# A change to a kernel

A Trainium2 kernel in raw Bass. Each change is traced through the code before it is run; then its result is given, and at the end why.

## The inputs

From the reference program:

~~~python
kernel_name = 'mk_seq_postln_d1_jaxref_r8_ddb7d6'
~~~

The reference program's inputs, by name, type and shape:

~~~text
L0_attn_x: float32 [2, 1024, 128]
L0_attn_norm_m_w: float32 [128]
L0_attn_in_proj_w: float32 [512, 128]
L0_attn_conv_w: float32 [256, 1, 4]
L0_attn_conv_b: float32 [256]
L0_attn_x_proj_w: float32 [33, 256]
L0_attn_dt_w: float32 [256, 1]
L0_attn_dt_b: float32 [256]
L0_attn_A_log: float32 [256, 16]
L0_attn_D_skip: float32 [256]
L0_attn_out_proj_w: float32 [128, 256]
L0_attn_norm_attn_w: float32 [128]
L0_attn_q_w: float32 [128, 128]
L0_attn_k_w: float32 [64, 128]
L0_attn_v_w: float32 [64, 128]
L0_attn_o_w: float32 [128, 128]
L0_attn_norm_ffn_w: float32 [128]
L0_attn_gate_w: float32 [341, 128]
L0_attn_up_w: float32 [341, 128]
L0_attn_down_w: float32 [128, 341]
L0_ffn_w1: float32 [128, 512]
L0_ffn_b1: float32 [512]
L0_ffn_w2: float32 [512, 128]
L0_ffn_b2: float32 [128]
~~~

## The kernel

This version passes the check below. Parts that the changes do not touch are left out, as marked.

~~~python
import concourse.bass as bass
from concourse import mybir
from contextlib import ExitStack
BATCH, SEQ, D = 2, 1024, 128
DI, NSTATE, DCONV = 256, 16, 4
HEADS, KV, HD = 4, 2, 32
FFN, MLP = 341, 512
CT = 512
NC = SEQ // CT
NH = DI // 128
NS, DS = 4, 32
NG, DG = NSTATE // NS, DI // DS
QT = SEQ // 128
FM = [128, 128, FFN - 256]
MM = MLP // 128
# ... lines 16 to 21 left out
def offsets(cols):
    at, out = 0, {}
# ... lines 24 to 27 left out
W_AT, W_ALL = offsets(W_COLS)
C_AT, C_ALL = offsets(C_COLS)
W_FIRST = W_AT["out"][0]
SIGNALS = {
    "a_ready": 1, "nega_ready": 1, "square_ready": 8, "meansq_ready": 8, "log_ready": 8, "rstd_ready": 8, "xn_ready": 2,
    "inproj_ready": 8, "tanh_ready": 8, "gated_ready": 8,
    "dtraw_ready": 2, "bcraw_ready": 2, "bc1_ready": 2, "bcrest_ready": 2, "bc2_ready": 2, "bcparts_ready": 2,
    "dtpre_ready": 4, "abs_ready": 2, "expabs_ready": 2, "log1p_ready": 2,
    "u_ready": 2, "resid_ready": 2, "relulog_ready": 2, "delta_ready": 2, "du0_ready": 1, "du1_ready": 1,
# ... lines 37 to 43 stand in the diff
    "maxrow_b_stored": 2, "scorest_ready": 48, "probs_ready": 48, "pv_ready": 12, "logden_ready": 2,
# ... lines 45 to 51 stand in the diff
def build(nc, x, wts, cst, convw, b2, out):
    fp32, bf16 = mybir.dt.float32, mybir.dt.bfloat16
    ALU, ACT, AX = mybir.AluOpType, mybir.ActivationFunctionType, mybir.AxisListType
    LN_EXP = "natural_log_exp_and_others"
    ctx = ExitStack()
    with ctx:
        def sb(name, shape, dt=fp32):
            return ctx.enter_context(nc.sbuf_tensor(name, shape, dt))
# ... lines 60 to 63 left out
        def W(name, a=0, b=None):
            at, n = W_AT[name]
            return w_sb[:, at + a:at + (n if b is None else b)]
# ... lines 67 to 73 stand in the diff
        wdt_sb = sb("wdt_sb", [128, NH, 128])
        wout_sb = sb("wout_sb", [128, NH, D])
        wq_sb = sb("wq_sb", [128, D])
        wk_sb = sb("wk_sb", [128, HEADS, HD])
        wv_sb = sb("wv_sb", [128, KV * HD])
# ... lines 79 to 88 left out
        x_sb = sb("x_sb", [128, SEQ])
# ... lines 90 to 102 left out
        NDEC, NDRV, NST, NHC = 6, 4, 12, 4
        decay_sb = sb("decay_sb", [128, NDEC, CT])
        drive_sb = sb("drive_sb", [128, NDRV, CT])
        state_sb = sb("state_sb", [128, NST, CT])
        hc_sb = sb("hc_sb", [128, NHC, CT])
        y_sb = dt_sb
# ... lines 109 to 115 left out
        h1_sb = zs_sb[:, 0, :, :].rearrange("p a t -> p (a t)")
        xn2_sb = e_sb[:, 0, :, :].rearrange("p a t -> p (a t)")
        attn_sb = l_sb[:, 1, :, :].rearrange("p a t -> p (a t)")
        vt_sb = sb("vt_sb", [128, QT, KV * HD])
        crep_b = crep_sb[:, :, :, :].rearrange("p c g t -> p (c g t)").bitcast(bf16)
        part_sb = [crep_b[:, 2 * SEQ * n:2 * SEQ * (n + 1)].rearrange("p (w t) -> p w t", w=2) for n in range(3)]
        rest_sb = drive_sb[:, :, :].rearrange("p (c w) t -> p c w t", c=NC)
        state_b = state_sb[:, :, :].rearrange("p a t -> p (a t)").bitcast(bf16)
        qstack = state_b[:, 0:2 * HEADS * SEQ].rearrange("p (m h t) -> p m h t", m=2, h=HEADS)
# ... lines 125 to 131 stand in the diff
        rden_sb = rstd_sb
        h2_sb = du_sb[:, 0, :, :].rearrange("p a t -> p (a t)")
        swi_sb = brep_sb[:, :, 0:3, :]
        s_sb = delta_sb[:, 0, :, :]
        ln1_sb = delta_sb[:, 1, :, :]
        gelu_sb = crep_sb
        stats_sb = sb("stats_sb", [128, QT, 6])
# ... lines 139 to 141 left out
        rs2_sb = sb("rs2_sb", [128, QT])
        ps = ctx.enter_context(nc.psum_tensor("ps", [128, 8 * CT], fp32))
        def bank(k, a=0, b=CT, rows=slice(0, 128)):
            return ps[rows, k * CT + a:k * CT + b]
        DU_BANK = [2, 6]
        XPROJ_BANK = [4, 6]
        B_BANK, C_BANK = [2, 0, 6, 6], [4, 4, 6, 6]
# ... lines 149 to 155 stand in the diff
        x_loaded = sem("x_loaded")
        out_free = sem("out_free")
        setup_dve = sem("setup_dve")
        setup_pool = sem("setup_pool")
        S = {name: sem(name) for name in SIGNALS}
        def twice(tile):
            return tile.rearrange("p (w t) -> p w t", w=1).to_broadcast([128, 2, CT])
        def turns(b):
            def wait(eng, name, k):
                eng.wait_ge(S[name], b * SIGNALS[name] + k)
            return wait
        def stack_target(u):
            c, m, pair = stack_unit(u)
            at = slice(c * CT, (c + 1) * CT)
            return kstack[0:96, m, :, at] if pair == 0 else qstack[0:96, m, 2 * pair - 2:2 * pair, at]
# ... lines 171 to 173 left out
        def _(sp):
            sp.dma_start(x_sb[:, :], x[:, 0:SEQ]).then_inc(x_loaded, 16)
            sp.dma_start(c_sb[:, :], cst).then_inc(consts_loaded, 16)
# ... lines 177 to 188 stand in the diff
        @block.gpsimd
        def _(pool):
            nc.gpsimd.memset(xn_sb[:, 0:DCONV - 1], 0.0)
            nc.gpsimd.memset(eps_sb[:, 0:1], EPS_RMS)
            nc.gpsimd.memset(eps_sb[:, 1:2], EPS_LN).then_inc(setup_pool, 1)
# ... lines 194 to 203 left out
            for n, scale in ((0, 0.5), (1, 1.0)):
                last = nc.gpsimd.tensor_scalar(selbc_sb[:, 16 * n:16 * n + 16, :],
                                               C("sum")[:, 16 * n:16 * n + 16].rearrange("p (n a) -> p n a", a=1)
                                               .to_broadcast([128, 16, 32]), scale, 1.0, ALU.mult, ALU.mult)
            last.then_inc(setup_pool, 1)
# ... lines 209 to 221 left out
            nc.gpsimd.tensor_copy(identb[:, :], C("ident"))
            nc.gpsimd.tensor_copy(maskb[:, :], C("mask")).then_inc(setup_pool, 1)
            with pool.Fori(0, BATCH) as b:
                wait = turns(b)
# ... lines 226 to 228 left out
                for k in range(32):
# ... lines 230 to 238 left out
                    nc.gpsimd.tensor_tensor(hc_sb[:, slot:slot + 2, :], state_sb[:, st:st + 2, :],
                                            twice(crep_sb[:, c, ng, :]), ALU.mult).then_inc(S["hc_ready"], 1)
                for c in range(NC):
                    at = slice(c * CT, (c + 1) * CT)
# ... lines 243 to 248 stand in the diff
            def squares(src, k):
                nc.scalar.activation(sq_sb[:, k % 2, :], src, ACT.Square).then_inc(S["square_ready"], 1)
            def rstd(wait, k, eps):
                wait(act, "meansq_ready", k + 1)
                nc.scalar.activation(log_sb[:, k % 2, :], bank(MEANSQ[k]), ACT.Ln,
                                     bias=eps_sb[:, eps:eps + 1]).then_inc(S["log_ready"], 1)
# ... lines 255 to 268 stand in the diff
                act.wait_ge(setup_dve, N_SETUP_DVE)
                def tanh_x(u):
                    wait(act, "inproj_ready", u + 1)
                    half = u % 2
                    nc.scalar.activation(v_sb[:, u, :], bank(IN_BANK[u]), ACT.Identity, bias=W("cb", half, half + 1))
# ... lines 274 to 279 left out
                def bc_part1(c):
                    wait(act, "bcraw_ready", c + 1)
                    nc.scalar.activation(bc1_sb[0:96, c, :], bank(XPROJ_BANK[c], rows=slice(0, 96)),
                                         ACT.Copy).then_inc(S["bc1_ready"], 1)
                def bc_part2(c):
                    wait(act, "bcrest_ready", c + 1)
                    nc.scalar.activation(bc2_sb[0:96, c, :], bcrest_sb[0:96, c, :],
                                         ACT.Copy).then_inc(S["bc2_ready"], 1)
# ... lines 288 to 322 left out
                act.wait_ge(out_free, 16 * b + 16)
                wait(act, "nega_ready", 1)
                for i in range(64):
# ... lines 326 to 331 left out
                    nc.scalar.activation(decay_sb[:, i % NDEC, :], bank(s), ACT.Exp,
                                         scale=nega_sb[:, col:col + 1]).then_inc(S["decay_ready"], 1)
# ... lines 334 to 340 left out
                        store_c1(3)
                    if i == 9:
# ... lines 343 to 368 stand in the diff
                                         banks(0, 2, rows=slice(96, 98)), ACT.Copy).then_inc(S["maxrow_a_stored"], 1)
                def exponential(v):
# ... lines 371 to 376 left out
                def inverse_sum(c):
                    wait(act, "pv_ready", 4 if c == 0 else 12)
                    nc.scalar.activation(log_sb[:, c, :], bank(7), ACT.Ln).then_inc(S["logden_ready"], 1)
# ... lines 380 to 390 left out
                for c in range(NC):
                    wait(act, "h2_ready", c + 1)
                    squares(h2_sb[:, c * CT:(c + 1) * CT], 4 + c)
                    rstd(wait, 4 + c, 0)
                act.preload_act_table_set("exp_and_others")
                for u in range(6):
                    rows = slice(0, FM[u % 3])
# ... lines 398 to 403 left out
                for c in range(NC):
                    wait(act, "centered_ready", c + 1)
                    squares(bank(4 + c), 6 + c)
                for c in range(NC):
                    rstd(wait, 6 + c, 1)
                for u in range(8):
                    m = u % MM
                    wait(act, "mlp_ready", u + 1)
# ... lines 412 to 417 stand in the diff
                wait(act, "logvar_ready", 1)
                nc.scalar.activation(rs2_sb[:, :], lv_sb[:, :], ACT.Exp,
                                     scale=-0.5).then_inc(S["rstd2_ready"], 1)
        @block.vector
        def _(dve):
            nc.vector.memset(kstack[96:98, 0, :, :], 1.0)
            dve.wait_ge(loaded, 32)
            nc.vector.tensor_scalar(win_sb[:, :], W("in"), W("nm"), None, ALU.mult).then_inc(setup_dve, 1)
            nc.vector.tensor_scalar(cbh_sb[:, :], W("cb"), 0.5, None, ALU.mult).then_inc(setup_dve, 1)
            dve.wait_ge(setup_dve, 2)
            for j in range(DCONV):
# ... lines 429 to 442 stand in the diff
                    nc.vector.scalar_tensor_tensor(out=xs_sb[:, u // 2, u % 2, :], in0=th_sb[:, u, :], scalar=1.0,
                                                   in1=v_sb[:, u, :], op0=ALU.add,
                                                   op1=ALU.mult).then_inc(S["gated_ready"], 1)
                def gate_z(u):
                    wait(dve, "tanh_ready", u + 1)
                    zs = zs_sb[:, u // 2 - 2, u % 2, :]
                    nc.vector.scalar_tensor_tensor(out=zs, in0=zs, scalar=1.0, in1=bank(IN_BANK[u]), op0=ALU.add,
                                                   op1=ALU.mult).then_inc(S["gated_ready"], 1)
                def dt(c):
                    wait(dve, "dtraw_ready", c + 1)
                    for h in range(NH):
                        nc.vector.tensor_scalar(dt_sb[:, c, h, :], bank(XPROJ_BANK[c] + 1), W("dtw", h, h + 1),
                                                W("dtb", h, h + 1), ALU.mult, ALU.add).then_inc(S["dtpre_ready"], 1)
                def bc_rest(c):
                    wait(dve, "bc1_ready", c + 1)
                    nc.vector.scalar_tensor_tensor(out=bcrest_sb[0:96, c, :], in0=bc1_sb[0:96, c, :],
                                                   scalar=C("less1")[0:96, :],
                                                   in1=bank(XPROJ_BANK[c], rows=slice(0, 96)), op0=ALU.mult,
                                                   op1=ALU.add).then_inc(S["bcrest_ready"], 1)
                def bc_parts(c):
                    wait(dve, "bc2_ready", c + 1)
                    nc.vector.scalar_tensor_tensor(out=bc_sb[0:96, c, :], in0=bc2_sb[0:96, c, :],
                                                   scalar=C("less2")[0:96, :], in1=bcrest_sb[0:96, c, :],
                                                   op0=ALU.mult, op1=ALU.add).then_inc(S["bcparts_ready"], 1)
                def store_c0(k):
                    wait(dve, "crep_ready", k + 1)
                    nc.vector.tensor_copy(crep_sb[:, 0, 2 * k:2 * k + 2, :],
                                          banks(C_BANK[k], 2)).then_inc(S["crep0_stored"], 1)
# ... lines 471 to 522 left out
                def finish_y(k):
                    h, c = k // NC, k % NC
                    wait(dve, "hc_summed", 32 * h + 8 * c + 24)
                    nc.vector.scalar_tensor_tensor(out=y_sb[:, c, h, :], in0=xs_sb[:, c, h, :],
                                                   scalar=dskh_sb[:, h:h + 1], in1=bank(4 + c), op0=ALU.mult,
                                                   op1=ALU.add).then_inc(S["yskip_ready"], 1)
                    wait(dve, "yskip_ready", k + 1)
                    nc.vector.tensor_tensor(y_sb[:, c, h, :], y_sb[:, c, h, :], zs_sb[:, c, h, :],
                                            ALU.mult).then_inc(S["y_ready"], 1)
                drive(0)
                for i in range(64):
# ... lines 534 to 536 left out
                    wait(dve, "decay_ready", i + 1)
                    if i % 2 == 0:
                        wait(dve, "drive_ready", i // 2 + 1)
# ... lines 540 to 545 left out
                    nc.vector.tensor_tensor_scan(state_sb[:, i % NST, :], decay_sb[:, i % NDEC, :],
                                                 drive_sb[:, i % NDRV, :], first,
                                                 ALU.mult, ALU.add).then_inc(S["state_ready"], 1)
# ... lines 549 to 551 left out
                        delta(1)
                    if i in (2, 8, 11):
# ... lines 554 to 582 stand in the diff
                    nc.vector.tensor_copy(maxpart_sb[:, c, :, 0], m).then_inc(S["maxpart_ready"], 1)
                    wait(dve, "maxpart_ready", 2 * c + 1)
# ... lines 585 to 587 left out
                    nc.vector.tensor_copy(qstack[96:98, 0, 2:4, c * CT:(c + 1) * CT],
                                          banks(2, 2, rows=slice(96, 98))).then_inc(S["maxrow_b_stored"], 1)
# ... lines 590 to 593 left out
                for n in range(QT * HEADS):
                    K = (n // HEADS + 1) * 128
# ... lines 596 to 601 stand in the diff
                weighted_values(1)
                for c in range(NC):
                    wait(dve, "oproj_ready", c + 1)
                    nc.vector.tensor_tensor(h2_sb[:, c * CT:(c + 1) * CT], h1_sb[:, c * CT:(c + 1) * CT], bank(c),
                                            ALU.add).then_inc(S["h2_ready"], 1)
                for c in range(NC):
                    wait(dve, "rstd_ready", 4 + c + 1)
                    nc.vector.tensor_tensor(xn2_sb[:, c * CT:(c + 1) * CT], h2_sb[:, c * CT:(c + 1) * CT],
                                            rstd_sb[:, c, :], ALU.mult).then_inc(S["xn3_ready"], 1)
                for u in range(6):
                    c, m = u // 3, u % 3
                    rows = slice(0, FM[m])
# ... lines 614 to 618 left out
                    nc.vector.tensor_tensor(swi_sb[rows, c, m, :], v_sb[rows, u % 4, :],
                                            bank(2 * (u % 2) + 1, rows=rows), ALU.mult).then_inc(S["swiglu_ready"], 1)
                for c in range(NC):
                    wait(dve, "down_ready", c + 1)
                    nc.vector.tensor_tensor(s_sb[:, c, :], h2_sb[:, c * CT:(c + 1) * CT], bank(6 + c),
                                            ALU.add).then_inc(S["h3_ready"], 1)
                    wait(dve, "h3_ready", c + 1)
                    nc.vector.tensor_tensor(s_sb[:, c, :], s_sb[:, c, :], x_sb[:, c * CT:(c + 1) * CT],
                                            ALU.add).then_inc(S["sum_ready"], 1)
                for c in range(NC):
                    wait(dve, "rstd_ready", 6 + c + 1)
                    nc.vector.tensor_tensor(ln1_sb[:, c, :], rstd_sb[:, c, :], bank(4 + c),
                                            ALU.mult).then_inc(S["ln1_ready"], 1)
                for t in range(QT):
                    wait(dve, "mlpout_ready", t // 4 + 1)
                    nc.vector.bn_stats(stats_sb[:, t, :], bank(6 + t // 4, (t % 4) * 128, (t % 4) * 128 + 128)
                                       ).then_inc(S["stats_ready"], 1)
                wait(dve, "stats_ready", QT)
# ... lines 637 to 642 stand in the diff
                for t in range(QT):
                    last = nc.vector.tensor_scalar(out_sb[:, t, :],
                                                   bank(6 + t // 4, (t % 4) * 128, (t % 4) * 128 + 128),
                                                   mv_sb[:, t, 0:1], rs2_sb[:, t:t + 1], ALU.subtract, ALU.mult)
                last.then_inc(S["out_ready"], 1)
        @block.tensor
        def _(pe):
            mm = nc.tensor.matmul
            def meansq(wait, k):
                wait(pe, "square_ready", k + 1)
# ... lines 653 to 663 stand in the diff
                    wait(pe, "xn_ready", c + 1)
                    if u == 4:
# ... lines 666 to 670 left out
                    if u < 4:
                        for j in range(DCONV):
                            last = mm(bank(IN_BANK[u]), wconv_sb[:, j, half * 128:(half + 1) * 128],
                                      xn_sb[:, c * CT + j:c * CT + j + CT], start=(j == 0), stop=(j == DCONV - 1))
                    else:
                        last = mm(bank(IN_BANK[u]), win_sb[:, DI + half * 128:DI + (half + 1) * 128],
                                  xn_sb[:, DCONV - 1 + c * CT:DCONV - 1 + (c + 1) * CT], start=True, stop=True)
                    last.then_inc(S["inproj_ready"], 1)
                def x_proj_dt(c):
                    wait(pe, "gated_ready", 2 * c + 2)
                    for h in range(NH):
                        last = mm(bank(XPROJ_BANK[c] + 1), wdt_sb[:, h, :], xs_sb[:, c, h, :], start=(h == 0),
                                  stop=(h == NH - 1))
                    last.then_inc(S["dtraw_ready"], 1)
                def x_proj_bc(c):
                    for h in range(NH):
                        last = mm(bank(XPROJ_BANK[c], rows=slice(0, 96)),
                                  wbc_sb[:, h, :, :].rearrange("p a n -> p (a n)"), xs_sb[:, c, h, :],
                                  start=(h == 0), stop=(h == NH - 1))
                    last.then_inc(S["bcraw_ready"], 1)
                def spread_b(k):
# ... lines 692 to 698 left out
                    for w in range(2):
                        n = 4 * (2 * (k % 2) + w)
                        last = mm(bank(B_BANK[k] + w), selbc_sb[0:96, n:n + 4, :].rearrange("p n r -> p (n r)"),
                                  bc_sb[0:96, c, :], start=True, stop=True)
                    last.then_inc(S["brep_ready"], 1)
                def spread_c(k):
# ... lines 705 to 711 left out
                    for w in range(2):
                        n = 16 + 4 * (2 * (k % 2) + w)
                        last = mm(bank(C_BANK[k] + w), selbc_sb[0:96, n:n + 4, :].rearrange("p n r -> p (n r)"),
                                  bc_sb[0:96, c, :], start=True, stop=True)
                    last.then_inc(S["crep_ready"], 1)
                for u in range(3):
                    in_proj(u)
                pe.wait_ge(setup_pool, 2)
# ... lines 720 to 728 left out
                def spread(q, k, src, ready):
                    pr, c, _, _ = scan_tile(8 * q)
                    for s in range(2):
                        h, j = (2 * pr + s) // 4, (2 * pr + s) % 4
# ... lines 733 to 738 stand in the diff
                wait(pe, "du0_ready", 1)
                spread(0, DU_BANK[0], du_sb, "durep_ready")
# ... lines 741 to 750 left out
                for i in range(64):
# ... lines 752 to 755 left out
                    if i == 2:
                        wait(pe, "decay_ready", 8)
                        spread(1, 0, delta_sb, "drep_ready")
                    if i == 4:
# ... lines 760 to 765 stand in the diff
                        wait(pe, "drive_ready", 4 * q)
                        spread(q + 1, DU_BANK[(q + 1) % 2], du_sb, "durep_ready")
                    if i % 8 == 0 and 1 < q < 8:
                        wait(pe, "decay_ready", 8 * q)
                        spread(q, 0, delta_sb, "drep_ready")
                    if pr == 2 and ng == 0 and s == 0:
                        wait(pe, "yskip_ready", c + 1)
# ... lines 773 to 812 stand in the diff
                        mm(bank(scores_bank(n) + k0 // CT, 0, k1 - k0), qstack[0:96, 0, h, i * 128:(i + 1) * 128],
                           kstack[0:96, 0, h // 2, k0:k1], start=True, stop=(k1 < K))
                    mm(bank(scores_bank(n) + k0 // CT, k1 - k0 - 128, k1 - k0), identb[:, :], maskb[:, :],
                       start=False, stop=True).then_inc(S["scores_ready"], 1)
                def max_rows(c):
                    wait(pe, "maxpart_ready", 2 * c + 2)
                    for h in range(HEADS):
                        for i in range(4):
                            last = mm(bank(h, i * 128, (i + 1) * 128, rows=slice(96, 98)),
                                      maxpart_sb[:, c, i * HEADS + h, :], identb[:, :], start=True, stop=True)
                    last.then_inc(S["maxrow_ready"], 1)
                def scores_t(v):
                    c, j, h, q0 = st_unit(v)
                    if v in (0, 16):
# ... lines 827 to 832 stand in the diff
                        wait(pe, "probs_ready", v - 5)
                    elif v >= 20:
                        wait(pe, "probs_ready", 16)
                    o = bank(st_bank(v), q0, CT)
                    at = slice(c * CT + q0, (c + 1) * CT)
                    mm(o, kstack[0:98, 0, h // 2, j * 128:(j + 1) * 128], qstack[0:98, 0, h, at], start=True,
                       stop=False)
                    last = mm(o, kstack[0:96, 1, h // 2, j * 128:(j + 1) * 128], qstack[0:96, 1, h, at], start=False,
                              stop=(j < 4 * c))
                    if j >= 4 * c:
                        last = mm(bank(st_bank(v), q0, q0 + 128), maskb[:, :], identb[:, :], start=False, stop=True)
                    last.then_inc(S["scorest_ready"], 1)
                def weighted(g):
# ... lines 846 to 849 left out
                    for k in (6, 7):
                        for h in range(HEADS):
                            kv = h // (HEADS // KV)
                            last = mm(bank(k, q0, CT, rows=slice(32 * h, 32 * h + 32)),
                                      vt_sb[:, j, kv * HD:(kv + 1) * HD] if k == 6 else C("ones")[:, 0:32],
                                      pt_sb[:, g % 2, h, q0:CT], start=(j == 0), stop=(j == 4 * c + 3))
                    last.then_inc(S["pv_ready"], 1)
                def stack(u):
# ... lines 858 to 865 stand in the diff
                        row = 64 * e if pair == 0 else 64 * (pair - 1) + 32 * e
                        rows = slice(row, row + 32)
                        for g, n in enumerate(parts[m]):
                            last = mm(bank(4 + 2 * (u % 2) + e, rows=slice(32 * g, 32 * g + 32)), identb[:, rows],
                                      part_sb[n][:, which, c * CT:(c + 1) * CT], start=True, stop=True)
# ... lines 871 to 880 stand in the diff
                    scores_t(v)
# ... lines 882 to 895 left out
                for c in range(NC):
                    meansq(wait, 4 + c)
                for u in range(6):
                    c, m = u // 3, u % 3
                    rows = slice(0, FM[m])
# ... lines 901 to 908 left out
                for c in range(NC):
                    for m in range(3):
                        wait(pe, "swiglu_ready", 3 * c + m + 1)
                        last = mm(bank(6 + c), wdown_sb[0:FM[m], m, :], swi_sb[0:FM[m], c, m, :], start=(m == 0),
                                  stop=(m == 2))
                    last.then_inc(S["down_ready"], 1)
                for c in range(NC):
                    wait(pe, "sum_ready", c + 1)
                    mm(bank(4 + c), C("center"), s_sb[:, c, :], start=True,
                       stop=True).then_inc(S["centered_ready"], 1)
                for c in range(NC):
                    meansq(wait, 6 + c)
                for u in range(8):
                    c, m = u // MM, u % MM
                    wait(pe, "ln1_ready", c + 1)
                    if u >= 4:
                        wait(pe, "gelu_ready", u - 3)
# ... lines 926 to 939 stand in the diff
def stack_unit(u):
    return u // 6, u // 3 % 2, u % 3
def stack_reader(u):
    return "stack_b_stored" if u == 1 else "stack_a_stored"
# ... lines 944 to 949 stand in the diff
def st_unit(v):
    c, g = (0, v // 4) if v < 16 else (1, v // 4 - 4)
    return c, g, v % 4, max(0, (g - 4 * c) * 128)
def kernel(**inputs):
    import numpy as np
# ... lines 955 to 975 left out
    consts = {
        "ident": eye, "center": eye - np.float32(1 / 128), "mean": np.full((128, 128), 1 / 128, np.float32),
        "selD": (p % 32 == q % 32).astype(np.float32),
        "sum": (p % 32 == np.arange(32)[None, :]).astype(np.float32),
        "mask": np.where(q > p, np.float32(-1e30), np.float32(0)),
        "ones": np.ones((128, 128), np.float32),
        "less1": -(p // 32 >= 1).astype(np.float32), "less2": -(p // 32 >= 2).astype(np.float32),
    }
# ... lines 984 to 990 stand in the diff
    out = nc.dram_tensor("out", (128, BATCH * QT, D), mybir.dt.float32, kind="ExternalOutput").ap()
    build(nc, *args, out)
    r = run_bass_kernel_spmd(nc, [arrays], core_ids=[0])
    return np.ascontiguousarray(r.results[0]["out"].transpose(1, 0, 2)).reshape(BATCH, SEQ, D)
~~~

## The check

Each version is built for the chip and then run in the instruction-level simulator with its race detector on. The run must end, and the outputs must be finite and agree with the reference within bounds. A version can fail by a data race, a semaphore race, a deadlock, NaN or inf, wrong values, a read of memory that it has not written, or a refusal by the build. The simulator fills memory that was never written with NaN and refuses most reads of bytes that still belong to an earlier tile.

## Change 1, to the kernel above

~~~diff
--- before.py
+++ after.py
@@ -37,7 +37,7 @@
     "brep_ready": 4, "crep_ready": 4, "brep_stored": 4, "crep0_stored": 2, "crep1_stored": 2,
     "drep_ready": 8, "durep_ready": 8, "decay_ready": 64, "drive_ready": 32, "state_ready": 64,
     "hc_ready": 32, "hc_summed": 64, "yskip_ready": 4, "y_ready": 4,
-    "outproj_ready": 2, "h1_ready": 2, "xn2_ready": 2, "qk_ready": 2, "v_ready": 2, "v_stored": 2,
+    "outproj_ready": 2, "h1_ready": 2, "xn2_ready": 2, "qk_ready": 2, "v_ready": 1, "v_stored": 1,
     "part1_ready": 2, "rest1_ready": 2, "part2_ready": 2, "part3_ready": 2,
     "stack_ready": 12, "stack_a_stored": 11, "stack_b_stored": 1,
     "scores_ready": 32, "max_ready": 32, "maxpart_ready": 4, "maxrow_ready": 2, "maxrow_a_stored": 2,
@@ -45,7 +45,7 @@
     "rden_ready": 2, "attn_stored": 2,
     "oproj_ready": 2, "h2_ready": 2, "xn3_ready": 2,
     "gateup_ready": 6, "gtanh_ready": 6, "gsilu_ready": 6, "swiglu_ready": 6,
-    "down_ready": 2, "h3_ready": 2, "sum_ready": 2, "centered_ready": 2, "ln1_ready": 2,
+    "down_ready": 2, "h3_ready": 2, "sum_ready": 2, "centered_ready": 2, "ln1_ready": 2, "ln1bias_ready": 2,
     "mlp_ready": 8, "gelu_ready": 8, "mlpout_ready": 2, "stats_ready": 8, "meanvar_ready": 8,
     "logvar_ready": 1, "rstd2_ready": 1, "out_ready": 1,
 }
@@ -67,7 +67,7 @@
         def C(name):
             at, n = C_AT[name]
             return c_sb[:, at:at + n]
-        b2_sb = sb("b2_sb", [1, D])
+        b2_sb = sb("b2_sb", [D, 1])
         win_sb = sb("win_sb", [128, 2 * DI])
         wconv_sb = sb("wconv_sb", [128, DCONV, DI])
         wbc_sb = sb("wbc_sb", [128, NH, 3, 32])
@@ -125,7 +125,8 @@
         kstack = sb("kstack", [128, 2, KV, SEQ], bf16)
         Q_PARTS = [(0, 0, 1), (1, 0, 2)]
         K_PARTS = [(0, 1, 0), (1, 2, 0)]
-        sq_sb, log_sb = decay_sb[:, 4:6, :], hc_sb[:, 0:2, :]
+        sq_sb = sb("sq_sb", [128, 2, CT])
+        log_sb = sb("log_sb", [128, 2, CT])
         pt_sb = brep_sb[:, :, :, :]
         negmax_sb = sb("negmax_sb", [128, QT * HEADS])
         maxpart_sb = sb("maxpart_sb", [128, NC, 16, 2], bf16)
@@ -149,7 +150,7 @@
         IN_BANK = [0, 1, 2, 3, 2, 5, 5, 5]
         def banks(k, n, rows=slice(0, 128)):
             return ps[rows, k * CT:(k + n) * CT].rearrange("p (w t) -> p w t", w=n)
-        MEANSQ = [4, 5, 6, 7, 6, 7, 6, 7]
+        MEANSQ = [4, 5, 4, 5, 6, 7, 6, 7, 4, 5]
         loaded = sem("loaded")
         rest_loaded = sem("rest_loaded")
         consts_loaded = sem("consts_loaded")
@@ -177,12 +178,12 @@
             sp.dma_start(w_sb[:, 0:W_FIRST], wts[:, 0:W_FIRST]).then_inc(loaded, 16)
             sp.dma_start(convw_sb[:, :, :].rearrange("p j d -> p (j d)"),
                          convw.to_broadcast([128, DCONV * DI])).then_inc(loaded, 16)
+            sp.dma_start(b2_sb[:, :], b2).then_inc(out_free, 16)
             sp.dma_start(w_sb[:, W_FIRST:], wts[:, W_FIRST:]).then_inc(rest_loaded, 16)
-            sp.dma_start(b2_sb[:, :], b2).then_inc(out_free, 16)
             for b in range(BATCH):
-                if b + 1 < BATCH:
-                    sp.wait_ge(S["sum_ready"], NC * (b + 1))
-                    sp.dma_start(x_sb[:, :], x[:, (b + 1) * SEQ:(b + 2) * SEQ]).then_inc(x_loaded, 16)
+                n = (b + 1) % BATCH
+                sp.wait_ge(S["sum_ready"], NC * (b + 1))
+                sp.dma_start(x_sb[:, :], x[:, n * SEQ:(n + 1) * SEQ]).then_inc(x_loaded, 16)
                 sp.wait_ge(S["out_ready"], b + 1)
                 sp.dma_start(out[:, b * QT:(b + 1) * QT, :], out_sb[:, :, :]).then_inc(out_free, 16)
             sp.wait_ge(out_free, 16 + 16 * BATCH)
@@ -243,6 +244,10 @@
                     wait(pool, "part2_ready", c + 1)
                     nc.gpsimd.tensor_tensor(part_sb[2][:, :, at], rest_sb[:, c, :, :], part_sb[1][:, :, at],
                                             ALU.subtract).then_inc(S["part3_ready"], 1)
+                for c in range(NC):
+                    wait(pool, "ln1_ready", c + 1)
+                    nc.gpsimd.tensor_tensor(s_sb[:, c, :], ln1_sb[:, c, :], b2_sb[:, :].to_broadcast([128, CT]),
+                                            ALU.add).then_inc(S["ln1bias_ready"], 1)
         @block.scalar
         def _(act):
             act.wait_ge(setup_pool, 1)
@@ -255,14 +260,16 @@
                 wait(act, "log_ready", k + 1)
                 nc.scalar.activation(rstd_sb[:, k % 2, :], log_sb[:, k % 2, :], ACT.Exp,
                                      scale=-0.5).then_inc(S["rstd_ready"], 1)
+            def first_norm(wait, x_loads, k):
+                act.wait_ge(x_loaded, x_loads)
+                for c in range(NC):
+                    squares(x_sb[:, c * CT:(c + 1) * CT], k + c)
+                for c in range(NC):
+                    rstd(wait, k + c, 0)
+            act.preload_act_table_set(LN_EXP)
+            first_norm(turns(0), 16, 0)
             with act.Fori(0, BATCH) as b:
                 wait = turns(b)
-                act.preload_act_table_set(LN_EXP)
-                act.wait_ge(x_loaded, 16 * b + 16)
-                for c in range(NC):
-                    squares(x_sb[:, c * CT:(c + 1) * CT], c)
-                for c in range(NC):
-                    rstd(wait, c, 0)
                 act.wait_ge(loaded, 32)
                 nc.scalar.activation(a_sb[:, :], W("alog"), ACT.Exp).then_inc(S["a_ready"], 1)
                 act.preload_act_table_set("exp_and_others")
@@ -343,26 +350,35 @@
                         tanh_z(6)
                     if i == 12:
                         tanh_z(7)
-                act.preload_act_table_set(LN_EXP)
-                for c in range(NC):
-                    wait(act, "h1_ready", c + 1)
-                    squares(h1_sb[:, c * CT:(c + 1) * CT], 2 + c)
-                    rstd(wait, 2 + c, 0)
-                for c in range(NC):
-                    at = slice(c * CT, (c + 1) * CT)
+                        act.preload_act_table_set(LN_EXP)
+                def part1(c):
                     wait(act, "qk_ready", c + 1)
-                    nc.scalar.activation(part_sb[0][:, :, at], banks(2 * c, 2),
+                    nc.scalar.activation(part_sb[0][:, :, c * CT:(c + 1) * CT], banks(2 * c, 2),
                                          ACT.Copy).then_inc(S["part1_ready"], 1)
-                for c in range(NC):
-                    at = slice(c * CT, (c + 1) * CT)
+                def part2(c):
                     wait(act, "rest1_ready", c + 1)
-                    nc.scalar.activation(part_sb[1][:, :, at], rest_sb[:, c, :, :],
+                    nc.scalar.activation(part_sb[1][:, :, c * CT:(c + 1) * CT], rest_sb[:, c, :, :],
                                          ACT.Copy).then_inc(S["part2_ready"], 1)
-                for u in range(12):
-                    if stack_reader(u) == "stack_a_stored":
-                        wait(act, "stack_ready", u + 1)
-                        nc.scalar.activation(stack_target(u), banks(4 + 2 * (u % 2), 2, rows=slice(0, 96)),
-                                             ACT.Copy).then_inc(S["stack_a_stored"], 1)
+                def store_stack(u):
+                    wait(act, "stack_ready", u + 1)
+                    nc.scalar.activation(stack_target(u), banks(4 + 2 * (u % 2), 2, rows=slice(0, 96)),
+                                         ACT.Copy).then_inc(S["stack_a_stored"], 1)
+                wait(act, "h1_ready", 1)
+                squares(h1_sb[:, 0:CT], 2)
+                rstd(wait, 2, 0)
+                part1(0)
+                wait(act, "h1_ready", 2)
+                squares(h1_sb[:, CT:], 3)
+                part2(0)
+                rstd(wait, 3, 0)
+                store_stack(0)
+                store_stack(2)
+                part1(1)
+                store_stack(3)
+                store_stack(4)
+                part2(1)
+                for u in range(5, 12):
+                    store_stack(u)
                 def max_rows(c):
                     wait(act, "maxrow_ready", c + 1)
                     nc.scalar.activation(qstack[96:98, 0, 0:2, c * CT:(c + 1) * CT],
@@ -412,6 +428,7 @@
                     nc.scalar.activation(gelu_sb[:, u // MM, m, :], bank(u % 4), ACT.Gelu,
                                          bias=W("b1", m, m + 1)).then_inc(S["gelu_ready"], 1)
                 act.preload_act_table_set(LN_EXP)
+                first_norm(wait, 16 * b + 32, 8)
                 wait(act, "meanvar_ready", 8)
                 nc.scalar.activation(lv_sb[:, :], mv_sb[:, :, 1], ACT.Ln,
                                      bias=eps_sb[:, 1:2]).then_inc(S["logvar_ready"], 1)
@@ -429,14 +446,16 @@
                 last = nc.vector.tensor_tensor(wconv_sb[:, j, :], win_sb[:, 0:DI], convw_sb[:, j, :], ALU.mult)
             last.then_inc(setup_dve, 1)
             assert N_SETUP_DVE == 3
-            with dve.Fori(0, BATCH) as b:
-                wait = turns(b)
-                dve.wait_ge(x_loaded, 16 * b + 16)
-                for c in range(NC):
-                    wait(dve, "rstd_ready", c + 1)
+            def first_norm(wait, x_loads, k):
+                dve.wait_ge(x_loaded, x_loads)
+                for c in range(NC):
+                    wait(dve, "rstd_ready", k + c + 1)
                     nc.vector.tensor_tensor(xn_sb[:, DCONV - 1 + c * CT:DCONV - 1 + (c + 1) * CT],
                                             x_sb[:, c * CT:(c + 1) * CT], rstd_sb[:, c, :],
                                             ALU.mult).then_inc(S["xn_ready"], 1)
+            first_norm(turns(0), 16, 0)
+            with dve.Fori(0, BATCH) as b:
+                wait = turns(b)
                 dve.wait_ge(setup_pool, 2)
                 def gate_x(u):
                     wait(dve, "tanh_ready", u + 1)
@@ -554,29 +573,28 @@
                         gate_z(5 + (2, 8, 11).index(i))
                     if i in (29, 37, 61):
                         finish_y((29, 37, 61).index(i))
-                finish_y(3)
-                for c in range(NC):
+                def add_mamba(c):
                     wait(dve, "outproj_ready", c + 1)
-                    nc.vector.tensor_tensor(h1_sb[:, c * CT:(c + 1) * CT], x_sb[:, c * CT:(c + 1) * CT], bank(c),
+                    nc.vector.tensor_tensor(h1_sb[:, c * CT:(c + 1) * CT], x_sb[:, c * CT:(c + 1) * CT], bank(2 + c),
                                             ALU.add).then_inc(S["h1_ready"], 1)
-                for c in range(NC):
+                def attention_norm(c):
                     wait(dve, "rstd_ready", 2 + c + 1)
                     nc.vector.tensor_tensor(xn2_sb[:, c * CT:(c + 1) * CT], h1_sb[:, c * CT:(c + 1) * CT],
                                             rstd_sb[:, c, :], ALU.mult).then_inc(S["xn2_ready"], 1)
-                for c in range(NC):
-                    wait(dve, "v_ready", c + 1)
-                    nc.vector.tensor_copy(vt_sb[:, 4 * c:4 * c + 4, :].rearrange("p a n -> p (a n)"),
-                                          bank(4 + c, 0, 256)).then_inc(S["v_stored"], 1)
-                for c in range(NC):
-                    at = slice(c * CT, (c + 1) * CT)
+                def rest(c):
                     wait(dve, "part1_ready", c + 1)
-                    nc.vector.tensor_tensor(rest_sb[:, c, :, :], banks(2 * c, 2), part_sb[0][:, :, at],
+                    nc.vector.tensor_tensor(rest_sb[:, c, :, :], banks(2 * c, 2),
+                                            part_sb[0][:, :, c * CT:(c + 1) * CT],
                                             ALU.subtract).then_inc(S["rest1_ready"], 1)
-                for u in range(12):
-                    if stack_reader(u) == "stack_b_stored":
-                        wait(dve, "stack_ready", u + 1)
-                        nc.vector.tensor_copy(stack_target(u), banks(4 + 2 * (u % 2), 2, rows=slice(0, 96))
-                                              ).then_inc(S["stack_b_stored"], 1)
+                add_mamba(0)
+                finish_y(3)
+                attention_norm(0)
+                add_mamba(1)
+                rest(0)
+                attention_norm(1)
+                wait(dve, "stack_ready", 2)
+                nc.vector.tensor_copy(stack_target(1), banks(6, 2, rows=slice(0, 96))
+                                      ).then_inc(S["stack_b_stored"], 1)
                 def max_parts(c):
                     m = negmax_sb[:, 16 * c:16 * c + 16]
                     wait(dve, "max_ready", 16 * c + 16)
@@ -596,6 +614,12 @@
                     wait(dve, "scores_ready", n + 1)
                     nc.vector.tensor_reduce(negmax_sb[:, n:n + 1], ps[:, scores_bank(n) * CT:scores_bank(n) * CT + K], AX.X,
                                             ALU.max, negate=True).then_inc(S["max_ready"], 1)
+                    if n == 3:
+                        rest(1)
+                    if n == 14:
+                        wait(dve, "v_ready", 1)
+                        nc.vector.tensor_copy(vt_sb[:, :, :].rearrange("p a n -> p (a n)"),
+                                              bank(4)).then_inc(S["v_stored"], 1)
                     if n % 16 == 15:
                         max_parts(n // 16)
                 weighted_values(0)
@@ -637,6 +661,7 @@
                 nc.vector.memset(spare_sb[:, :], 0.0)
                 for t in range(QT):
                     nc.vector.bn_aggr(mv_sb[:, t, :], stats_sb[:, t, :]).then_inc(S["meanvar_ready"], 1)
+                first_norm(wait, 16 * b + 32, 8)
                 wait(dve, "rstd2_ready", 1)
                 wait(dve, "meanvar_ready", 8)
                 dve.wait_ge(out_free, 16 * b + 16)
@@ -653,11 +678,10 @@
                 mm(bank(MEANSQ[k]), C("mean"), sq_sb[:, k % 2, :], start=True,
                    stop=True).then_inc(S["meansq_ready"], 1)
             pe.wait_ge(consts_loaded, 16)
-            pe.wait_ge(out_free, 16)
+            for c in range(NC):
+                meansq(turns(0), c)
             with pe.Fori(0, BATCH) as b:
                 wait = turns(b)
-                for c in range(NC):
-                    meansq(wait, c)
                 pe.wait_ge(setup_dve, N_SETUP_DVE)
                 def in_proj(u):
                     c, half = u // 2 % 2, u % 2
@@ -733,6 +757,28 @@
                         rows = slice(32 * j, 32 * j + 32)
                         last = mm(bank(k + s), C("selD")[rows, :], src[rows, c, h, :], start=True, stop=True)
                     last.then_inc(S[ready], 1)
+                def out_proj(c):
+                    if c == 0:
+                        pe.wait_ge(setup_pool, 3)
+                        wait(pe, "drive_ready", 28)
+                    wait(pe, "y_ready", NC + c + 1)
+                    for h in range(NH):
+                        last = mm(bank(2 + c), wout_sb[:, h, :], y_sb[:, c, h, :], start=(h == 0), stop=(h == NH - 1))
+                    last.then_inc(S["outproj_ready"], 1)
+                def qk(c):
+                    if c == 0:
+                        wait(pe, "decay_ready", 64)
+                    wait(pe, "xn2_ready", c + 1)
+                    xn2 = xn2_sb[:, c * CT:(c + 1) * CT]
+                    mm(bank(2 * c), wq_sb[:, :], xn2, start=True, stop=True)
+                    mm(bank(2 * c + 1), wk_sb[:, :, :].rearrange("p a n -> p (a n)"), xn2, start=True,
+                       stop=True).then_inc(S["qk_ready"], 1)
+                def values():
+                    wait(pe, "stack_a_stored", stack_reads(10))
+                    for t in range(QT):
+                        last = mm(bank(4, 64 * t, 64 * t + 64), xn2_sb[:, t * 128:(t + 1) * 128], wv_sb[:, :],
+                                  start=True, stop=True)
+                    last.then_inc(S["v_ready"], 1)
                 wait(pe, "delta_ready", 1)
                 wait(pe, "brep_stored", 2)
                 spread(0, 0, delta_sb, "drep_ready")
@@ -760,6 +806,10 @@
                         in_proj(6)
                     if i == 6:
                         in_proj(7)
+                    if i == 60:
+                        out_proj(0)
+                    if i == 62:
+                        meansq(wait, 2)
                     if i == 8:
                         wait(pe, "gated_ready", 8)
                     if i % 8 == 4 and q < 7:
@@ -773,40 +823,24 @@
                     wait(pe, "hc_ready", i // 2 + 1)
                     mm(bank(4 + c, rows=slice(32 * j, 32 * j + 32)), C("sum"), hc_sb[:, i % NHC, :],
                        start=(ng == 0), stop=(ng == NG - 1)).then_inc(S["hc_summed"], 1)
-                pe.wait_ge(setup_pool, 3)
-                for c in range(NC):
-                    wait(pe, "y_ready", NC + c + 1)
-                    for h in range(NH):
-                        last = mm(bank(c), wout_sb[:, h, :], y_sb[:, c, h, :], start=(h == 0), stop=(h == NH - 1))
-                    last.then_inc(S["outproj_ready"], 1)
-                for c in range(NC):
-                    meansq(wait, 2 + c)
-                for c in range(NC):
-                    wait(pe, "xn2_ready", c + 1)
-                    xn2 = xn2_sb[:, c * CT:(c + 1) * CT]
-                    wait(pe, "h1_ready", 2)
-                    mm(bank(2 * c), wq_sb[:, :], xn2, start=True, stop=True)
-                    mm(bank(2 * c + 1), wk_sb[:, :, :].rearrange("p a n -> p (a n)"), xn2, start=True,
-                       stop=True).then_inc(S["qk_ready"], 1)
-                    for t in range(4):
-                        last = mm(bank(4 + c, 64 * t, 64 * t + 64), xn2[:, t * 128:(t + 1) * 128], wv_sb[:, :],
-                                  start=True, stop=True)
-                    last.then_inc(S["v_ready"], 1)
+                qk(0)
+                out_proj(1)
+                meansq(wait, 3)
                 def scores(n):
                     i, h = n // HEADS, n % HEADS
                     K = (i + 1) * 128
                     if n == 0:
                         wait(pe, "stack_a_stored", stack_reads(2))
                         wait(pe, "stack_b_stored", 1)
-                    if n == 2:
+                    if n == 6:
                         wait(pe, "rest1_ready", NC)
                     if n == 16:
                         wait(pe, "stack_a_stored", stack_reads(8))
                         wait(pe, "maxrow_a_stored", 1)
                         wait(pe, "maxrow_b_stored", 1)
-                    elif 4 <= n < 16:
+                    elif 8 <= n < 16:
                         wait(pe, "max_ready", n - 3)
-                    elif n >= 18:
+                    elif 2 <= n < 6 or n >= 18:
                         wait(pe, "max_ready", n - 1)
                     for k0 in range(0, K, CT):
                         k1 = min(k0 + CT, K)
@@ -827,6 +861,7 @@
                         wait(pe, "maxrow_a_stored", c + 1)
                         wait(pe, "maxrow_b_stored", c + 1)
                         wait(pe, "stack_a_stored", stack_reads(6 * c + 5))
+                        wait(pe, "v_stored", 1)
                     if 2 <= v < 16:
                         wait(pe, "probs_ready", v - 1)
                     elif v >= 22:
@@ -858,8 +893,6 @@
                     c, m, pair = stack_unit(u)
                     which, parts = (1, K_PARTS) if pair == 0 else (0, Q_PARTS)
                     wait(pe, "part3_ready" if m else "part2_ready", c + 1)
-                    if u == 0:
-                        wait(pe, "v_stored", NC)
                     if u >= 2:
                         wait(pe, stack_reader(u - 2), stack_reads(u - 2))
                     for e in range(2):
@@ -871,10 +904,13 @@
                     last.then_inc(S["stack_ready"], 1)
                 for u in range(3):
                     stack(u)
+                qk(1)
                 for n in range(16):
                     scores(n)
                     if 3 <= n < 12:
                         stack(n)
+                    if n == 12:
+                        values()
                 max_rows(0)
                 for v in range(16):
                     scores(16 + v)
@@ -926,14 +962,16 @@
                     mm(bank(u % 4), W("w1", m * 128, (m + 1) * 128), ln1_sb[:, c, :], start=True,
                        stop=True).then_inc(S["mlp_ready"], 1)
                 for c in range(NC):
+                    meansq(wait, 8 + c)
+                for c in range(NC):
                     wait(pe, "gelu_ready", MM * (c + 1))
+                    wait(pe, "ln1bias_ready", c + 1)
                     for t in range(4):
                         o = bank(6 + c, t * 128, (t + 1) * 128)
-                        mm(o, ln1_sb[:, c, t * 128:(t + 1) * 128], C("ident"), start=True, stop=False)
-                        mm(o, C("ones")[0:1, :], b2_sb[:, :], start=False, stop=False)
                         for m in range(MM):
-                            last = mm(o, gelu_sb[:, c, m, t * 128:(t + 1) * 128], W("w2", m * 128, (m + 1) * 128),
-                                      start=False, stop=(m == MM - 1))
+                            mm(o, gelu_sb[:, c, m, t * 128:(t + 1) * 128], W("w2", m * 128, (m + 1) * 128),
+                               start=(m == 0), stop=False)
+                        last = mm(o, s_sb[:, c, t * 128:(t + 1) * 128], C("ident"), start=False, stop=True)
                     last.then_inc(S["mlpout_ready"], 1)
 def scan_tile(i):
     return i // 16, (i // 8) % 2, (i // 2) % 4, i % 2
@@ -944,6 +982,8 @@
 def stack_reads(u):
     return sum(stack_reader(v) == stack_reader(u) for v in range(u + 1))
 def scores_bank(n):
+    if n < 4:
+        return n % 2
     return n % 4 if n < 16 else 2 * (n % 2)
 def st_bank(v):
     return 4 + v % 2 if v < 16 else (v - 16) % 6
@@ -984,7 +1024,7 @@
     cst = np.ascontiguousarray(np.concatenate([consts[k] for k in C_COLS], axis=1).astype(np.float32))
     arrays = {
         "x": np.ascontiguousarray(f["attn_x"].reshape(BATCH * SEQ, D).T), "wts": wts, "cst": cst,
-        "convw": np.ascontiguousarray(f["attn_conv_w"][:, 0, :].T.reshape(1, -1)), "b2": f["ffn_b2"].reshape(1, D),
+        "convw": np.ascontiguousarray(f["attn_conv_w"][:, 0, :].T.reshape(1, -1)), "b2": f["ffn_b2"].reshape(D, 1),
     }
     nc = bacc.Bacc("TRN2", target_bir_lowering=False, num_devices=1)
     args = [nc.dram_tensor(n, a.shape, mybir.dt.float32, kind="ExternalInput").ap() for n, a in arrays.items()]
~~~

### Trace

1. The hunks in order.
 - `SIGNALS`: `v_ready` and `v_stored` become 1, and `ln1bias_ready` is new with 2.
 - `b2_sb` becomes [D, 1].
 - `sq_sb` and `log_sb` get their own SBUF.
 - `MEANSQ` becomes `[4, 5, 4, 5, 6, 7, 6, 7, 4, 5]`.
 - SP loads `b2` earlier and reloads x in every trip.
 - Pool adds `s_sb = ln1_sb + b2`.
 - ACT hoists `first_norm` and repeats it at the loop tail with k = 8, 9. Its attention prologue is interleaved.
 - DVE does the same with `first_norm`, `add_mamba`, `attention_norm`, `rest` and the v copy.
 - PE hoists `meansq` 0 and 1, moves `out_proj(0)` to i = 60 and `meansq(2)` to i = 62, and splits `qk` and `values`. It drops the `v_stored` wait in `stack(0)`, changes the `scores` waits, and adds the bias through `s_sb`.
 - `scores_bank` uses banks 0 and 1 for n < 4. The host reshapes `b2`.

2. Counts of the rotated norm. Before the loop k = 0, 1 give `meansq_ready` 2. Trip 0 does k = 2..9 and ends at 10. In trip 1, k = 2 waits for 8 + 3 = 11, which is the next increment. `xn_ready` stands at 2 on entry and 4 after trip 0; trip 1 waits for 2 + c + 1 = 3, 4. `x_loaded` gives 16, then 32 and 48 against `16 * b + 32`. These counts close.

3. Can the x reload overwrite x while it is read? SP waits `sum_ready` for `NC * (b + 1)`. DVE raises it after `s_sb + x_sb`, which follows its norm and `add_mamba`. ACT's squares lie before `rstd_ready`, which DVE waited on. Closed.

4. Who orders Pool's read of `b2_sb` after its DMA? ACT executes `act.wait_ge(out_free, 16 * b + 16)` before the decays, and DVE's `decay_ready` wait carries that to `ln1_ready`. The new write to `s_sb` lands on data read by the centering matmul, whose `centered_ready` precedes `ln1_ready`. PE waits `ln1bias_ready` before reading it. Closed.

5. Does PE at i = 60 and i = 62 block a producer? `out_proj(0)` waits `y_ready` 3, from `finish_y(2)` at DVE i = 61. That waits `hc_summed` 32 + 24 = 56, and PE has issued 60. Bank 2 was last read by drive tiles of q = 6, covered by `drive_ready` 28. `meansq(2)` waits `square_ready` 3, hence `h1_ready` 1, hence DVE past i = 63. State slot 63 reuses slot 51, and the pair containing it needs no sum beyond 62. DVE issues `add_mamba(0)` before `finish_y(3)`, so `hc_summed` 64 is not needed first. No cycle in the printed lines.

6. `meansq(2)` writes bank 4 while the scan still accumulates. At i = 62, `scan_tile` gives c = 1, so the open sum is in bank 5. Bank 4 was last read by `finish_y(2)`, before the `y_ready` 3 that PE waited on. The clear of written-bits is per bank, so bank 5 keeps its sum. Closed.

7. `meansq(3)` writes bank 5 = `MEANSQ[3]`. Its last reader was `finish_y(3)`, and `out_proj(1)` waits `y_ready` 4 before it. The write is ordered after the old reader. The next question is whether ACT's read of bank 5 is ordered before the next writer.

8. The ACT queue at this point reads: `wait(act, "h1_ready", 2)`, `squares(h1_sb[:, CT:], 3)`, `part2(0)`, `rstd(wait, 3, 0)`, `store_stack(0)`. The read of bank 5 is the Ln inside `rstd(3)`: `nc.scalar.activation(log_sb[:, k % 2, :], bank(MEANSQ[k]), ACT.Ln, ...)`. It is queued after `part2(0)`, which raises `part2_ready` to 1.

9. The PE queue reads: `qk(0)`, `out_proj(1)`, `meansq(3)`, then `stack(0)` from `for u in range(3)`. For u = 0, `stack_unit` gives c = 0, m = 0, pair = 0. Its only wait is `wait(pe, "part3_ready" if m else "part2_ready", c + 1)`, that is `part2_ready` 1. The branch `if u >= 2` does not apply, and the old `if u == 0: wait(pe, "v_stored", NC)` is deleted. The loop writes `bank(4 + 2 * (u % 2) + e, ...)`, so e = 0 writes bank 4 and e = 1 writes bank 5, rows 0..95, all 512 columns.

10. Could something else order Ln(3) before `stack(0)`? PE's waits up to there are `xn2_ready` 1, `y_ready` 4, `square_ready` 4 and `part2_ready` 1. `square_ready` 4 comes from `squares(3)` and `part2_ready` 1 from `part2(0)`, both ahead of Ln(3) on ACT. `xn2_ready` 2 would imply `rstd_ready` 4 and thus Ln(3), but it is waited only in `qk(1)`, after the three stacks. `stack(2)` waits `stack_a_stored` 1, behind `rstd(3)`, but that is also after `stack(0)`. Nothing orders the pair.

11. In the old code `stack(0)` waited `v_stored` NC. DVE copied v after `xn2_ready` 2, hence after `rstd_ready` 4, and `MEANSQ[3]` was bank 7. Both protections are gone for bank 5. The timing is close as well: completion of `part2(0)` releases `stack(0)` and frees ACT for Ln(3), with `meansq(3)` able to run during `part2(0)`. The PSUM page of the Trainium skill says that a TensorE write and a ScalarE read of one bank and quadrant at the same time raise a collision, and that the hardware does not arbitrate. Here even the bytes coincide. Bank 4 is safe: Ln(2) precedes `part1(0)` and so `part2(0)`.

12. Remaining places. `scores` 2..5 wait `max_ready` n - 1, the reader two back in banks 0 and 1. n = 6 waits `rest1_ready` 2, raised after DVE's n = 3. n = 8 waits `max_ready` 5, the reader of bank 0. `stack(6)` needs `part2_ready` 2, which ACT gives after `store_stack(4)`. `values()` waits `stack_reads(10)` = 10, past unit 10's read of bank 4. The v copy follows `v_ready`, and `scores_t` waits `v_stored`. The tail `meansq` 8 and 9 reuse banks 4 and 5 after `ln1_ready` 2. No cycle appears.

13. Space: `sq_sb` and `log_sb` add 8192 bytes per partition, and `b2_sb` shrinks. The full total cannot be formed because declarations are left out.

14. Weighing: the build and semaphore counts look sound in the printed lines. The one fault is ACT's Ln(3) read of bank 5 against PE's `stack(0)` write of bank 5. No wait orders them on any schedule, so the race detector should report it in trip 0, before any output comparison. The forecast is a data race in PSUM.

Verdict before the run: it fails with a data race (chance of passing: 5 in 100).

### Result

The version failed with a data race.

~~~text
PsumBankConflict: PSUM bank conflict (core 0): PE WRITE(ps) and the earlier Activation READ(ps) both use PSUM bank 5, partitions 0-31, and nothing orders them: the earlier instruction is Activation instruction #106 and engine PE is only synchronized with Activation instructions through #105.
Prior Instruction I-668 : ACT Activation wait:S[meansq_ready]>=R[Activation_tmp_335] out=[dt.float32@log_sb_set+512:[[1024, 128], [1, 512]]] in=[dt.float32@ps_set+2560:[[4096, 128], [1, 512]], dt.float32@eps_sb_set:[[2, 128], [1, 1]], 1, 0] func=ActivationFunctionType.Ln  update:S[log_ready]++1
Current Instruction I-2289 :  PE Matmult out=[dt.float32@ps_set+2560:[[4096, 32], [1, 512]]] in=[dt.bfloat16@crep_sb_set+1024:[[8192, 128], [1, 512]], dt.bfloat16@identb_set+64:[[128, 128], [1, 32]]] start_tensor_calc=True stop_tensor_calc=True tile_size=(128, 32) tile_position=(0, 0) 
~~~

## Trying a fix

Steps 8 to 11 found this fault. Instruction #106, I-668, is `Ln` of norm 3 reading bank 5; I-2289 is `stack(0)` writing it. PE is synchronised only through #105, which fits `part2(0)`. PE must wait for `log_ready` 4; that count orders exactly this read.

~~~diff
--- before.py
+++ after.py
@@ -894,4 +894,6 @@
                     which, parts = (1, K_PARTS) if pair == 0 else (0, Q_PARTS)
                     wait(pe, "part3_ready" if m else "part2_ready", c + 1)
+                    if u == 0:
+                        wait(pe, "log_ready", 4)
                     if u >= 2:
                         wait(pe, stack_reader(u - 2), stack_reads(u - 2))
~~~

PE writes bank 5 only after norm 3's `Ln` has finished. `meansq(3)` is queued before `stack(0)`, so the wait closes no cycle. `log_ready` gains 2 before the loop and 8 a trip, so trip 1 needs 12, reached by its own norm 3. Later increments follow on ACT. No space or signal is added. The remaining risk is a second fault in the reordered stages or the left-out lines, hidden by this early stop. Chance of passing: 77 in 100.

The patched version passed the check.

The run confirms that the wait ends the reported race and that no second fault stops the check; the patched version was not run on a chip. The patch cures the fault, and `stack(0)` gives up any overlap with Ln(3). "PE must wait for `log_ready` 4" is too strong: `rstd_ready` 4 would order the pair too, as would queuing `rstd(wait, 3, 0)` before `part2(0)` on ACT.

## Why change 1 failed

The rule, from the message and the PSUM page, is that a PE write and an ACT read of one bank and quadrant must be ordered. Before change 1, `MEANSQ[3]` was 7 and `stack(0)` waited `v_stored` NC.

A chip could be harmed too (not run): the PSUM page gives `PSUM_COLLISION` and wrong reads when the two overlap, and a `stack(0)` that finishes first would leave Ln reading other data.

The trace in hindsight. The forecast was right. Steps 8 to 10 decided it.

Step 10 is false where it says "PE's waits up to there are `xn2_ready` 1, `y_ready` 4, `square_ready` 4 and `part2_ready` 1". `qk(0)` also waits `decay_ready` 64. That ACT increment precedes Ln(3), so the conclusion stands.

Step 5 rests partly on left-out lines of the scan loop, and step 13 leaves the space total open. The patched version, which keeps the rest of change 1, passed, so the build found space and the run showed no deadlock. The trace named no second fault.

To carry over. When a change deletes a wait and reorders an engine's queue, check for each reused PSUM bank that the next writer's waits reach the last reader itself, and not merely an instruction queued just before it on the same engine.
